# The PSUM destination of the tensor engine's keep-busy transposes in the fused self-attention, cross-attention and feed-forward kernel

A Trainium2 kernel in raw Bass, reviewed for correctness before it was run.

## The reference

~~~python
import numpy as np
import jax
import jax.numpy as jnp
def _softmax(x, axis=-1):
    return jax.nn.softmax(x, axis=axis)
def _gelu(x):
    return jax.nn.gelu(x, approximate=True)
def _silu(x):
    return jax.nn.silu(x)
def _sigmoid(x):
    return jax.nn.sigmoid(x)
def _layernorm(x, axis=-1, eps=1e-05):
    m = jnp.mean(x, axis=axis, keepdims=True)
    v = jnp.var(x, axis=axis, keepdims=True)
    return (x - m) / jnp.sqrt(v + eps)
def _scatter_add(tgt, idx, src, axis=0):
    return tgt.at[idx].add(src)
def _segment_sum(src, seg, n):
    return jax.ops.segment_sum(src, seg, n)
kernel_name = 'mk_xattn_seq_d1_seqx_r4_1e631f'
def setup_inputs(seed: int=0):
    np.random.seed(seed)
    _w = jnp.asarray
    def _rec_inputs():
        import jax
        import jax.numpy as jnp
        _rk = jax.random.key(seed)
        x = 7.22e-05 + 1 * jax.random.normal(jax.random.fold_in(_rk, 1), (32, 256, 256), jnp.float32)
        _lenS = 256 - jax.random.randint(jax.random.fold_in(_rk, 7), (32,), 0, max(1, 256 // 4) + 1, jnp.int32)
        _lenS2 = 256 - jax.random.randint(jax.random.fold_in(_rk, 8), (32,), 0, max(1, 256 // 4) + 1, jnp.int32)
        _ctx_768P = jax.random.normal(jax.random.fold_in(_rk, 11), (32, 16, 192), jnp.float32)
        _ctx_768c = jax.random.dirichlet(jax.random.fold_in(_rk, 511), 0.3 * jnp.ones((16,), jnp.float32), (32, 256))
        _ctx_768t = jnp.einsum('bsk,bkd->bsd', _ctx_768c, _ctx_768P)
        _ctx_768t = _ctx_768t * jax.lax.rsqrt(jnp.mean(jnp.square(_ctx_768t)) + 1e-12) * 0.953939
        ctx_768 = -0.00055796 + 0.999787 * (_ctx_768t + 0.3 * jax.random.normal(jax.random.fold_in(_rk, 611), (32, 256, 192), jnp.float32))
        return (x, ctx_768)
    x, ctx_768 = _rec_inputs()
    def _L0_xattn_setup():
        import jax, jax.numpy as jnp
        import numpy as np
        D_MODEL = 256
        D_COND = 192
        N_HEADS = 16
        D_HEAD = 64
        D_ATTN = N_HEADS * D_HEAD
        D_FF = 4 * D_MODEL
        def _layernorm(x, g, b, eps=1e-05):
            mu = jnp.mean(x, axis=-1, keepdims=True)
            var = jnp.var(x, axis=-1, keepdims=True)
            return (x - mu) * jax.lax.rsqrt(var + eps) * g + b
        def _attention(xq, xkv, wq, wk, wv, wo, bo):
            B, S, _ = xq.shape
            T = xkv.shape[1]
            q = (xq @ wq).reshape(B, S, N_HEADS, D_HEAD)
            k = (xkv @ wk).reshape(B, T, N_HEADS, D_HEAD)
            v = (xkv @ wv).reshape(B, T, N_HEADS, D_HEAD)
            scale = D_HEAD ** (-0.5)
            attn = jnp.einsum('bihd,bjhd->bhij', q, k) * scale
            attn = jax.nn.softmax(attn, axis=-1)
            out = jnp.einsum('bhij,bjhd->bihd', attn, v).reshape(B, S, D_ATTN)
            return out @ wo + bo
        key = jax.random.key(seed)
        ks = jax.random.split(key, 16)
        B, S, T = (8, 256, 64)
        n = jax.random.normal
        inp = {'x': n(ks[0], (B, S, D_MODEL), jnp.float32), 'cond_emb': n(ks[1], (B, T, D_COND), jnp.float32), 'ln1_g': jnp.ones((D_MODEL,), jnp.float32), 'ln1_b': jnp.zeros((D_MODEL,), jnp.float32), 'ln2_g': jnp.ones((D_MODEL,), jnp.float32), 'ln2_b': jnp.zeros((D_MODEL,), jnp.float32), 'ln3_g': jnp.ones((D_MODEL,), jnp.float32), 'ln3_b': jnp.zeros((D_MODEL,), jnp.float32), 'sa_wq': n(ks[2], (D_MODEL, D_ATTN), jnp.float32) * D_MODEL ** (-0.5), 'sa_wk': n(ks[3], (D_MODEL, D_ATTN), jnp.float32) * D_MODEL ** (-0.5), 'sa_wv': n(ks[4], (D_MODEL, D_ATTN), jnp.float32) * D_MODEL ** (-0.5), 'sa_wo': n(ks[5], (D_ATTN, D_MODEL), jnp.float32) * D_ATTN ** (-0.5), 'sa_bo': jnp.zeros((D_MODEL,), jnp.float32), 'ca_wq': n(ks[6], (D_MODEL, D_ATTN), jnp.float32) * D_MODEL ** (-0.5), 'ca_wk': n(ks[7], (D_COND, D_ATTN), jnp.float32) * D_COND ** (-0.5), 'ca_wv': n(ks[8], (D_COND, D_ATTN), jnp.float32) * D_COND ** (-0.5), 'ca_wo': n(ks[9], (D_ATTN, D_MODEL), jnp.float32) * D_ATTN ** (-0.5), 'ca_bo': jnp.zeros((D_MODEL,), jnp.float32), 'ff_w1': n(ks[10], (D_MODEL, 2 * D_FF), jnp.float32) * D_MODEL ** (-0.5), 'ff_b1': jnp.zeros((2 * D_FF,), jnp.float32), 'ff_w2': n(ks[11], (D_FF, D_MODEL), jnp.float32) * D_FF ** (-0.5), 'ff_b2': jnp.zeros((D_MODEL,), jnp.float32)}
        return inp
    _L0_xattn_all = _L0_xattn_setup()
    _L0_xattn_in = {k: v for k, v in _L0_xattn_all.items() if k in ('ln1_g', 'ln1_b', 'ln2_g', 'ln2_b', 'ln3_g', 'ln3_b', 'sa_wq', 'sa_wk', 'sa_wv', 'sa_wo', 'sa_bo', 'ca_wq', 'ca_wk', 'ca_wv', 'ca_wo', 'ca_bo', 'ff_w1', 'ff_b1', 'ff_w2', 'ff_b2')}
    del _L0_xattn_all
    return {'x': x, 'ctx_768': ctx_768, 'L0_xattn_ln1_g': _L0_xattn_in['ln1_g'], 'L0_xattn_ln1_b': _L0_xattn_in['ln1_b'], 'L0_xattn_ln2_g': _L0_xattn_in['ln2_g'], 'L0_xattn_ln2_b': _L0_xattn_in['ln2_b'], 'L0_xattn_ln3_g': _L0_xattn_in['ln3_g'], 'L0_xattn_ln3_b': _L0_xattn_in['ln3_b'], 'L0_xattn_sa_wq': _L0_xattn_in['sa_wq'], 'L0_xattn_sa_wk': _L0_xattn_in['sa_wk'], 'L0_xattn_sa_wv': _L0_xattn_in['sa_wv'], 'L0_xattn_sa_wo': _L0_xattn_in['sa_wo'], 'L0_xattn_sa_bo': _L0_xattn_in['sa_bo'], 'L0_xattn_ca_wq': _L0_xattn_in['ca_wq'], 'L0_xattn_ca_wk': _L0_xattn_in['ca_wk'], 'L0_xattn_ca_wv': _L0_xattn_in['ca_wv'], 'L0_xattn_ca_wo': _L0_xattn_in['ca_wo'], 'L0_xattn_ca_bo': _L0_xattn_in['ca_bo'], 'L0_xattn_ff_w1': _L0_xattn_in['ff_w1'], 'L0_xattn_ff_b1': _L0_xattn_in['ff_b1'], 'L0_xattn_ff_w2': _L0_xattn_in['ff_w2'], 'L0_xattn_ff_b2': _L0_xattn_in['ff_b2']}
def reference(x, ctx_768, L0_xattn_ln1_g, L0_xattn_ln1_b, L0_xattn_ln2_g, L0_xattn_ln2_b, L0_xattn_ln3_g, L0_xattn_ln3_b, L0_xattn_sa_wq, L0_xattn_sa_wk, L0_xattn_sa_wv, L0_xattn_sa_wo, L0_xattn_sa_bo, L0_xattn_ca_wq, L0_xattn_ca_wk, L0_xattn_ca_wv, L0_xattn_ca_wo, L0_xattn_ca_bo, L0_xattn_ff_w1, L0_xattn_ff_b1, L0_xattn_ff_w2, L0_xattn_ff_b2):
    import jax
    import jax.numpy as jnp
    def _L0_xattn_ref(x, cond_emb, ln1_g, ln1_b, ln2_g, ln2_b, ln3_g, ln3_b, sa_wq, sa_wk, sa_wv, sa_wo, sa_bo, ca_wq, ca_wk, ca_wv, ca_wo, ca_bo, ff_w1, ff_b1, ff_w2, ff_b2):
        import jax, jax.numpy as jnp
        import numpy as np
        D_MODEL = 256
        D_COND = 192
        N_HEADS = 16
        D_HEAD = 64
        D_ATTN = N_HEADS * D_HEAD
        D_FF = 4 * D_MODEL
        def _layernorm(x, g, b, eps=1e-05):
            mu = jnp.mean(x, axis=-1, keepdims=True)
            var = jnp.var(x, axis=-1, keepdims=True)
            return (x - mu) * jax.lax.rsqrt(var + eps) * g + b
        def _attention(xq, xkv, wq, wk, wv, wo, bo):
            B, S, _ = xq.shape
            T = xkv.shape[1]
            q = (xq @ wq).reshape(B, S, N_HEADS, D_HEAD)
            k = (xkv @ wk).reshape(B, T, N_HEADS, D_HEAD)
            v = (xkv @ wv).reshape(B, T, N_HEADS, D_HEAD)
            scale = D_HEAD ** (-0.5)
            attn = jnp.einsum('bihd,bjhd->bhij', q, k) * scale
            attn = jax.nn.softmax(attn, axis=-1)
            out = jnp.einsum('bhij,bjhd->bihd', attn, v).reshape(B, S, D_ATTN)
            return out @ wo + bo
        h = _layernorm(x, ln1_g, ln1_b)
        x = _attention(h, h, sa_wq, sa_wk, sa_wv, sa_wo, sa_bo) + x
        h = _layernorm(x, ln2_g, ln2_b)
        x = _attention(h, cond_emb, ca_wq, ca_wk, ca_wv, ca_wo, ca_bo) + x
        h = _layernorm(x, ln3_g, ln3_b)
        p = h @ ff_w1 + ff_b1
        a, gate = (p[..., :D_FF], p[..., D_FF:])
        h = a * jax.nn.gelu(gate, approximate=False) @ ff_w2 + ff_b2
        return h + x
    x = _L0_xattn_ref(x, ctx_768, L0_xattn_ln1_g, L0_xattn_ln1_b, L0_xattn_ln2_g, L0_xattn_ln2_b, L0_xattn_ln3_g, L0_xattn_ln3_b, L0_xattn_sa_wq, L0_xattn_sa_wk, L0_xattn_sa_wv, L0_xattn_sa_wo, L0_xattn_sa_bo, L0_xattn_ca_wq, L0_xattn_ca_wk, L0_xattn_ca_wv, L0_xattn_ca_wo, L0_xattn_ca_bo, L0_xattn_ff_w1, L0_xattn_ff_b1, L0_xattn_ff_w2, L0_xattn_ff_b2)
    return x
_drawn_inputs = setup_inputs
def setup_inputs(seed=0):
    import zlib
    import numpy as np
    out = dict(_drawn_inputs(seed))
    spreads = {'L0_xattn_ln1_g': (1.0, 0.2),
     'L0_xattn_ln1_b': (0.0, 0.1),
     'L0_xattn_ln2_g': (1.0, 0.2),
     'L0_xattn_ln2_b': (0.0, 0.356),
     'L0_xattn_ln3_g': (1.0, 0.2),
     'L0_xattn_ln3_b': (0.0, 0.1),
     'L0_xattn_sa_bo': (0.0, 0.1),
     'L0_xattn_ca_bo': (0.0, 0.1),
     'L0_xattn_ff_b1': (0.0, 0.1),
     'L0_xattn_ff_b2': (0.0, 0.1)}
    factors = {}
    for name, (base, spread) in spreads.items():
        noise = np.random.default_rng([zlib.crc32(name.encode()), seed]).standard_normal(out[name].shape)
        drawn = base * np.exp(spread * noise) if base else spread * noise
        out[name] = jnp.asarray(drawn.astype(out[name].dtype))
    for name, factor in factors.items():
        out[name] = (out[name] * factor).astype(out[name].dtype)
    return out
~~~

## The kernel before

This version failed with a data race:

~~~text
PsumBankConflict: PSUM bank conflict (core 0): DVE READ(unit_ps) and the earlier PE WRITE(unit_ps) both use PSUM bank 7, partitions 0-31, and nothing orders them: the earlier instruction is PE instruction #46 and engine DVE is only synchronized with PE instructions through #32. Two engines may not access one 2048-byte PSUM bank within the same 32-partition quadrant at the same time, reads included and whether or not their bytes overlap (here partitions 0-127 on PE and 0-127 on DVE): the bank is one single-ported RAM per partition and the hardware does not arbitrate. On trn2 the NEFF runs to completion and NRT reports TRAINIUM_NC_ERROR_TYPE_PSUM_COLLISION (NRT_EXEC_COMPLETED_WITH_ERR, code 1004), a colliding read can return corrupted data and a colliding Activation or DVE write is mostly dropped; measured for every pairing of a PE write, an Activation read or write and a DVE read or write in one block, clean across quadrants and across banks. Order the two with a semaphore wait, or put them on different banks. (neuron-cc's scheduler fences such pairs, in a pass concourse does not run; Tile serializes the accesses to each PSUM bank.)
Prior Instruction I-1716 :  PE Matmult out=[dt.float32@unit_ps_set+1536:[[2048, 128], [1, 128]]] in=[dt.float32@ident_set:[[128, 128], [1, 128]], dt.float32@ident_set:[[128, 128], [1, 128]]] start_tensor_calc=True stop_tensor_calc=True is_transpose=True tile_size=(128, 128) tile_position=(0, 0) 
[cut]
~~~

Parts that the change does not touch are left out, as marked.

~~~python
from contextlib import ExitStack
from concourse import mybir
F32 = mybir.dt.float32
F32R = mybir.dt.float32r
ALU = mybir.AluOpType
ACT = mybir.ActivationFunctionType
AX_X = mybir.AxisListType.X
P = 128
D = 256
DK = D // P
S = 256
IT = S // P
H = 16
DH = 64
DA = H * DH
PAIRS = H // 2
HALF = PAIRS // 2
BEGUN = 4
WHOLE = 3
FF_WHOLE = 2
STARTING, TURNING = 6, 4
LOADING, FF_LOADING = 12, 12
LOADS_FROM, FF_LOADS_FROM = 3, 3
WARM, WARM_AGAIN = 28, 14
STEPS = PAIRS // 2
K_BEHIND_Q, QK_APART, QK_RING = 368, 640, 2688
SHIFTED_W1, SHIFTED_W2, SHIFTED_ROWS = 32, 80, 16
RING = 4
BLK = 32
NB = P // BLK
ROWS = 2 * IT
BANKS = 4
MOVES = 16 * NB
STAGES = 3
EPS = 1e-5
SCALE = DH ** -0.5
DFF = 4 * D
FT = DFF // P
WCOLS = 2048
QUARTER = WCOLS // 4
FILL, START, SECOND = ("nxt",), ("cur", "nxt"), ("prv", "cur", "nxt")
STEADY, LAST, DRAIN = ("old", "prv", "cur", "nxt"), ("old", "prv", "cur"), ("old", "prv")
LEFT, RIGHT = slice(0, DH), slice(DH, 2 * DH)
STEP_UNITS = (
# ... lines 45 to 50 left out
ORDER = [user for step in STEP_UNITS for user in step]
BANK_OF = {("qk", 3): 3, ("qk", 4): 2, ("qk", 5): 1, ("wo", 1): 0,
# ... lines 53 to 56 left out
LAST_ATTENDED = (3, 2, 0, 3)
TURNED, DOWN = 2, (1, 3)
# ... lines 59 to 102 left out
PIECES = (("qk", 0), ("qk", 2), ("qk", 4), ("v", 0), ("qk", 6), ("v", 1), ("wo", 0), ("wo", 1))
QUERIES = (0, 1, 2, 4)
OUTPUT = (6, 7)
# ... lines 106 to 117 left out
def block_kernel(nc, x, ctx, ln1_g, ln1_b, ln2_g, ln2_b, ln3_g, ln3_b, sa_wq, sa_wk, sa_wv, sa_wo, sa_bo,
                 ca_wq, ca_wk, ca_wv, ca_wo, ca_bo, ff_w1, ff_b1, ff_w2, ff_b2, out):
    B = x.shape[0]
    DC = ca_wk.shape[0]
    stack = ExitStack()
    with stack:
        def sb(name, shape, dt=F32):
            return stack.enter_context(nc.sbuf_tensor(name, shape, dt))
        def psum(name, shape):
            return stack.enter_context(nc.psum_tensor(name, shape, F32))
        def sem(name):
            return stack.enter_context(nc.semaphore(name))
        x_sa = nc.dram_tensor("x_sa_dram", (B, S, D), F32).ap()
        x_ca = nc.dram_tensor("x_ca_dram", (B, S, D), F32).ap()
        rows_t = nc.dram_tensor("rows_t_dram", (DK, P, S), F32).ap()
        s_ps = psum("s_ps", [P, 2, 2, IT * S])
        unit_ps = psum("unit_ps", [P, BANKS, 2 * S])
        w_hi = sb("w_hi", [P, 4, WCOLS], F32R)
        w_lo = sb("w_lo", [P, 4, WCOLS], F32R)
# ... lines 137 to 140 left out
        out_bias = sb("out_bias", [P, 3, D])
        ident = sb("ident", [P, P])
        neg_half = sb("neg_half", [P, IT])
        eps = sb("eps", [P, IT])
# ... lines 145 to 191 left out
        PARAMS = 16 * 8
# ... lines 193 to 281 left out
        TOTAL = 2 * B
# ... lines 283 to 302 left out
        def attended_bank(b, n):
            return unit_ps[:, LAST_ATTENDED[n] if isinstance(b, int) and b == TOTAL - 1 else bank_of(("a", n)), :]
        w1_v = ff_w1.rearrange("(k p) n -> p k n", p=P)
        ff_weights = (w1_v[:, 0, :], w1_v[:, 1, :], ff_w2.rearrange("(k p) n -> p k n", p=P))
# ... lines 307 to 355 left out
        def _(sp):
# ... lines 357 to 464 left out
                load_piece(i)
            load_norm(sp, 1, ln2_g, ln2_b, param_ld)
            load_norm(sp, 2, ln3_g, ln3_b, param_ld)
            sp.dma_start(b1_col[:], ff_b1.rearrange("(k p) -> p k", p=P),
                         allow_slow_non_contiguous=True).then_inc(param_ld, 16)
            for i, b in enumerate((sa_bo, ca_bo, ff_b2)):
                sp.dma_start(out_bias[:, i, :], b.unsqueeze(0).broadcast_to([P, D])).then_inc(param_ld, 16)
            over_attention(sp, attention_iteration, LOADS_FROM + LOADING, FF_LOADS_FROM + FF_LOADING)
            def iteration(t, parts, _parity):
                if by_blocks(t, parts):
                    store_row_blocks(ff, t + 1, FF_WHOLE)
                if "prv" in parts:
                    sp.wait_ge(ff.y_done, IT * t)
                    sp.dma_start(tiles(out[t - 1]), x_out[:]).then_inc(ff.stored, 16)
                if by_blocks(t, parts):
                    load_rows_transposed(ff, t + 1, FF_WHOLE)
                if "cur" in parts and parts != START:
                    sp.wait_ge(ff.stored, 16 * t)
                    sp.wait_ge(ff.xrb_done, t)
                    sp.dma_start(x_res[:], tiles(x_ca[t])).then_inc(ff.res_ld, 16)
                if rows_ahead(t, parts):
                    load_rows(t + 2, x_ca[t + 2].rearrange("(p i) d -> p i d", i=IT))
            over_batches(sp, B, iteration)
            sp.wait_ge(ff.stored, 16 * B)
        @block.tensor
        def _(pe):
            def three(a_hi, a_lo, b_hi, b_lo):
                return [(a_hi, b_hi), (a_hi, b_lo), (a_lo, b_hi)]
            def product(dst, terms, start=True, stop=True):
                for n, (a, b) in enumerate(terms):
                    last = nc.tensor.matmul(dst, a, b, start=start and n == 0, stop=stop and n == len(terms) - 1)
                return last
            def scores(t, m):
                g = t * PAIRS + m
                r = m % RING
                pe.wait_ge(at.qk_lo, g + 1)
                at_least(pe, at.exp_done, g - 1)
                for it in range(IT):
                    rows = slice(it * P, (it + 1) * P)
                    for n, (q, k) in enumerate(((qk_hi, qk_hi), (qk_hi, qk_lo), (qk_lo, qk_hi))):
                        for hd, part in enumerate((LEFT, RIGHT)):
                            last = nc.tensor.matmul(s_ps[:, m % 2, hd, it * S:(it + 1) * S], q[r][part, 0, rows],
                                                    k[r][part, 1, :], start=n == 0, stop=n == 2)
                last.then_inc(at.s_full, 1)
            def attend(b, n, home):
                o = attended_bank(b, n)
                pe.wait_ge(*landed(b, n, home))
                pe.wait_ge(at.v_done, 4 * b + (2 if n < STEPS // 2 else 4))
                for i in range(2):
                    p = pT[:, n, :, i, :].rearrange("p a (j h i c) -> p j h i a c", j=IT, h=2, i=IT)
                    for jt in range(IT):
                        for hd, part in enumerate((LEFT, RIGHT)):
                            last = nc.tensor.matmul(o[part, i * S:(i + 1) * S], v_f[:, jt, 2 * (2 * n + i) + hd, :],
                                                    p[:, jt, hd], start=jt == 0, stop=jt == IT - 1)
                last.then_inc(at.o_full, 1)
            def projection(slot, cols, side, tokens):
                terms = []
                for k in range(DK):
                    w = slice(k * DA + cols.start, k * DA + cols.stop)
                    if side == 1 and k == DK - 1:
                        terms += [(w_hi[:, slot, w], hT_hi[:, side, k, tokens]), (w_lo[:, slot, w], hT_hi[:, side, k, tokens])]
                    else:
                        terms += three(w_hi[:, slot, w], w_lo[:, slot, w], hT_hi[:, side, k, tokens], hT_lo[:, side, k, tokens])
                return terms
            def project_out(b, half, it, home):
                ph = pass_of(b, home)
                bank = unit_ps[:, bank_of(("wo", half)), :]
                if it == 0:
                    if isinstance(b, int) and b == ph.first:
                        piece_done(pe, ph, ("wo", half))
                    pe.wait_ge(at.a_lo_done, b * STEPS + 2 * half + 2)
                rows = slice(it * P, (it + 1) * P)
                last = product(bank[:, it * D:(it + 1) * D],
                               [term for m in range(half * HALF, (half + 1) * HALF)
                                for term in three(a_hi[:, m, rows], a_lo[:, m, rows], w_hi[:, 3, m * D:(m + 1) * D],
                                                  w_lo[:, 3, m * D:(m + 1) * D])])
                if it == IT - 1:
                    last.then_inc(at.wo_full, 1)
            def queries(b, m, home):
                ph = pass_of(b, home)
                if m == 0:
                    pe.wait_ge(at.x_lo, b + 1)
                if isinstance(b, int) and b == ph.first and m % 2 == 0:
                    piece_done(pe, ph, ("qk", m))
                product(unit_ps[:, bank_of(("qk", m)), 0:S], projection(0, slice(m * P, (m + 1) * P), 0, slice(0, S)))
            def keys(b, m, home):
                ph = pass_of(b, home)
                if m == 0 and ph.has_ctx:
                    pe.wait_ge(at.ctx_lo, 2 * (b - ph.first + 1))
                product(unit_ps[:, bank_of(("qk", m)), S:2 * S],
                        projection(1, slice(m * P, (m + 1) * P), ph.kv, slice(0, S))).then_inc(at.qk_full, 1)
            def run_unit(t, home, unit, part):
                b = batch_of(t, part)
                ph = pass_of(b, home)
                first = isinstance(b, int) and b == ph.first
                bank = unit_ps[:, bank_of(unit), :]
                at.bank_free(pe, t if (unit, part) in ORDER else t - 1, unit)
                if unit[0] == "qk":
                    queries(b, unit[1], home)
                    keys(b, unit[1], home)
                elif unit[0] == "v":
                    _, c, jt = unit
                    if first and jt == 0:
                        piece_done(pe, ph, ("v", c))
                    rows = slice(jt * P, (jt + 1) * P)
                    cols = slice(c * HALF * P, (c + 1) * HALF * P)
                    product(bank, [(h, w) for w, h in projection(2, cols, ph.kv, rows)]).then_inc(at.v_full, 1)
                elif unit[0] == "wo":
                    for it in range(IT):
                        project_out(b, unit[1], it, home)
                elif unit[0] == "a":
                    attend(b, unit[1], home)
                else:
                    pe.wait_ge(at.ln_done, b + 1)
                    for k in range(DK):
                        for it in range(IT):
                            last = nc.tensor.transpose(bank[:, k * S + it * P:k * S + (it + 1) * P],
                                                       x_n[:, it, k * P:(k + 1) * P], ident[:])
                    last.then_inc(at.x_full, 1)
            def hidden(t, m, parity):
                g = t * FT + m
                if m == 0:
                    pe.wait_ge(ff.x_lo, t + 1)
                at_least(pe, ff.hid_done, g - 3)
                for half in range(2):
                    cols = slice(half * DFF + m * P, half * DFF + (m + 1) * P)
                    last = product(s_ps[:, m % 4 // 2, m % 2, half * S:(half + 1) * S],
                                   [term for k in range(DK) for term in three(w_hi[:, k, cols], ff_w1_lo[:, k, cols],
                                                                              ff_rows_hi[:, parity, k, :],
                                                                              ff_rows_lo[:, parity, k, :])])
                last.then_inc(ff.p_full, 1)
            def down(b, m):
                pe.wait_ge(ff.u_lo, b * FT + m + 1)
                if m == 0:
                    at_least(pe, ff.y_done, IT * b)
                for it, bank in enumerate(unit_ps[:, i, :] for i in DOWN):
                    rows = slice(it * P, (it + 1) * P)
                    last = product(bank[:, 0:D], three(hid_hi[:, m, rows], hid_lo[:, m, rows],
                                                       ff_w2_hi[:, m * D:(m + 1) * D], ff_w2_lo[:, m * D:(m + 1) * D]),
                                   start=m == 0, stop=m == FT - 1)
                    if m == FT - 1:
                        last.then_inc(ff.w2_full, 1)
            def transpose_rows(b, bank):
                pe.wait_ge(ff.ln_done, b + 1)
                for k in range(DK):
                    for it in range(IT):
                        last = nc.tensor.transpose(bank[:, k * S + it * P:k * S + (it + 1) * P],
                                                   x_n[:, it, k * P:(k + 1) * P], ident[:])
                last.then_inc(ff.x_full, 1)
            def end_attention():
                last = TOTAL - 1
                pe.wait_ge(at.wo_done, 2 * last - 1)
                for it in range(IT):
                    project_out(last, 0, it, ca)
                pe.wait_ge(ff_lo_done, 2)
                for m in range(BEGUN - 1):
                    hidden(0, m, 0)
                attend(last, 3, ca)
                hidden(0, BEGUN - 1, 0)
                for it in range(IT):
                    project_out(last, 1, it, ca)
            def begin_end(t):
                at.bank_free(pe, t + 1, ("wo", 1))
                for it in range(IT):
                    project_out(t - 1, 1, it, ca)
                pe.wait_ge(at.exp_done, TOTAL * PAIRS)
                transpose_rows(0, s_ps[:, 1, 1, :])
                pe.wait_ge(at.v_done, 4 * t + 4)
                attend(t, 0, ca)
                attend(t, 1, ca)
                pe.wait_ge(at.wo_done, 2 * t)
                attend(t, 2, ca)
            def attention_iteration(t, parts, home):
                if parts == DRAIN:
                    end_attention()
                    return
                for n in range(STEPS):
                    if "cur" in parts:
                        scores(t, 2 * n)
                        scores(t, 2 * n + 1)
                    units = units_of(t, n, parts)
                    if n == 3 and "prv" in parts and "nxt" in parts:
                        if by_tensor(t + 1):
                            run_unit(t, home, ("wo", 0), "prv")
                        for m in range(3):
                            at.bank_free(pe, t, ("qk", m))
                            queries(t + 1, m, home)
                        for m in range(3):
                            keys(t + 1, m, home)
                        if not by_tensor(t + 1):
                            run_unit(t, home, ("wo", 0), "prv")
                    else:
                        for unit, part in units:
                            run_unit(t, home, unit, part)
                    if n == 2 and parts == FILL:
                        keep_busy(WARM_AGAIN)
                    if n == 3 and parts == LAST:
                        begin_end(t)
            def keep_busy(times):
                for _ in range(times):
                    nc.tensor.transpose(unit_ps[:, 3, 0:P], ident[:], ident[:])
            pe.wait_ge(const_ready, 4)
            keep_busy(WARM)
            over_attention(pe, attention_iteration)
            def iteration(t, parts, parity):
                for m in range(FT):
                    if "cur" in parts and not (parts == START and m < BEGUN):
                        hidden(t, m, parity)
                    if m == BEGUN + 1 and parts == START:
                        pe.wait_ge(at.wo_done, 2 * TOTAL)
                        transpose_rows(1, unit_ps[:, TURNED, :])
                    if m < 2 and "prv" in parts:
                        down(t - 1, m + FT - 2)
                    if m == BEGUN and parts == START:
                        pe.wait_ge(at.wo_done, 2 * TOTAL - 1)
                        pe.wait_ge(ff_w2_split, 1)
                    if "cur" in parts:
                        for d in {4: (0,), 5: (1,), 6: (2, 3), 7: (4, 5)}.get(m, ()) if parts == START else (m - 2,) if m >= 2 else ():
                            down(t, d)
            over_batches(pe, B, iteration)
        @block.scalar
        def _(act):
            def split_piece(p):
                i = p % len(PIECES)
                act.wait_ge(piece_ld[i], 16 * (2 if p >= len(PIECES) and i in OUTPUT else len(columns(PIECES[i])[0])))
                if p >= len(PIECES):
                    act.wait_ge(ca_ld, 16 * 16)
                    kind, j = PIECES[i]
                    if kind == "qk":
                        act.wait_ge(at.qk_full, (B - 1) * PAIRS + j + 2)
                    elif kind == "v":
                        act.wait_ge(at.v_full, 4 * (B - 1) + 2 * j + 2)
                    else:
                        act.wait_ge(at.wo_full, 2 * (B - 1) + j + 1)
                for slot in columns(PIECES[i])[0]:
                    op = nc.scalar.activation(columns_of(w_hi, PIECES[i], slot), columns_of(w_stage, PIECES[i], slot % STAGES), ACT.Copy,
                                              scale=SCALE if p < len(PIECES) and slot == 0 else 1.0)
                op.then_inc(w_hi_done, 1)
            def split_ff_weight(k):
                act.wait_ge(ff_ld[k], 16 * 4)
                nc.scalar.activation(ff_w2_hi if k == DK else w_hi[:, k, :], w_stage[:, k, :], ACT.Copy).then_inc(ff_hi_done, 1)
            def load_rows(sems, ph, b):
                at_least(act, sems.ln_done, b)
                if sems is ff:
                    act.wait_ge(at.ln_done, TOTAL)
                    act.wait_ge(at.stored, 16 * (B + 1))
                elif ph is ca:
                    act.wait_ge(at.stored, 16 * (b - B + 1))
                rows = ph.x_in[0 if sems is ff else b - ph.first]
                whole = sems is ff or by_tensor(b)
                act.dma_start(x_ln[:], tiles(rows) if whole else rows.rearrange("(p i) d -> p i d", i=IT)).then_inc(sems.x_ld, 16)
            def normalise(sems, b):
                act.wait_ge(sems.x_ld, 16 * (b + 1))
                act.wait_ge(sems.rstd_ready, b + 1)
                whole = sems is ff or by_tensor(b)
                if whole:
                    at_least(act, sems.x_full, b)
                else:
                    act.wait_ge(at.x_full, WHOLE)
                    at_least(act, at.row_blocks, b - WHOLE)
                for it in range(IT):
                    op = nc.scalar.activation(shuffled(x_n[:, it, :]) if whole else x_n[:, it, :],
                                              straight(x_ln[:, it, :]) if whole else x_ln[:, it, :], ACT.Identity,
                                              bias=ln_shift[:, it:it + 1], scale=rstd[:, it:it + 1])
                op.then_inc(sems.ln_done, 1)
            def scale_rows(b, home):
                g = pass_of(b, home).norm
                act.wait_ge(at.rows_ld, 16 * (b - WHOLE + 1))
                if isinstance(b, int) and b == ca.first:
                    act.wait_ge(rows_scaled, 2)
                act.wait_ge(at.x_lo, b)
                for k in range(DK):
                    op = nc.scalar.activation(hT[:, k, :].rearrange("p (q r i) -> p q i r", q=NB, i=IT),
                                              rows_in[:, k, :].rearrange("p (q i r) -> p q i r", q=NB, i=IT),
                                              ACT.Identity, bias=ln_bias[:, g, k:k + 1], scale=ln_gain[:, g, k:k + 1])
                op.then_inc(at.h_done, 1)
            def exponentials(t, m):
                act.wait_ge(at.max_done, t * PAIRS + m + 1)
                at_least(act, at.blocks_done, t * PAIRS + m - 1)
                for r in range(ROWS):
                    scored = s_ps[:, m % 2, r // IT, r % IT * S:(r % IT + 1) * S]
                    op = nc.scalar.activation(probs[:, m % 2, r, :].rearrange("p (j b c) -> p j b c", j=IT, c=BLK),
                                              scored.rearrange("p (j c b) -> p j b c", j=IT, c=BLK),
                                              ACT.Exp, bias=neg_max[:, m % RING, r:r + 1],
                                              accum_out=row_sum[:, m % RING, r:r + 1])
                op.then_inc(at.exp_done, 1)
            def attended_hi(b, n):
                act.wait_ge(at.o_full, b * STEPS + n + 1)
                if n % 2 == 0:
                    at_least(act, at.wo_full, 2 * b - 2 + n // 2 + 1)
                nc.scalar.copy(a_hi[:, 2 * n:2 * n + 2, :],
                               attended_bank(b, n).rearrange("p (i s) -> p i s", i=2)).then_inc(at.a_hi_done, 1)
            def split_rows(b, free):
                if free:
                    at_least(act, at.qk_full, b * PAIRS)
                else:
                    at_least(act, at.v_full, 4 * b)
                act.wait_ge(at.h_done, b + 1)
                nc.scalar.copy(hT_hi[:, 0, :, :], hT[:]).then_inc(at.x_hi, 1)
            def split_context(b):
                at_least(act, at.v_full, 4 * b)
                act.wait_ge(at.ctx_ld, 16 * (b - ca.first + 1))
                at_least(act, at.ctx_lo, 2 * (b - ca.first))
                nc.scalar.copy(hT_hi[:, 1, :, :], ctx_in[:]).then_inc(at.ctx_hi, 1)
            def split_unit(t, unit, part):
                b = batch_of(t, part)
                bank = unit_ps[:, bank_of(unit), :]
                if unit[0] == "qk":
                    act.wait_ge(at.qk_full, b * PAIRS + unit[1] + 1)
                    nc.scalar.copy(qk_hi[unit[1] % RING],
                                   bank.rearrange("p (a s) -> p a s", a=2)).then_inc(at.qk_hi, 1)
                elif unit[0] == "v":
                    _, c, jt = unit
                    act.wait_ge(at.v_full, 4 * b + 2 * c + jt + 1)
                    at_least(act, at.o_full, b * STEPS - 2 + 2 * c)
                    nc.scalar.copy(v_f[:, jt, c * PAIRS:(c + 1) * PAIRS, :],
                                   bank.rearrange("p (h d) -> p h d", d=DH)).then_inc(at.v_done, 1)
            def gelu(t, m):
                g = t * FT + m
                act.wait_ge(ff.p_full, g + 1)
                at_least(act, ff.hid_done, g - 1)
                nc.scalar.activation(gate[:, m % 2, :], s_ps[:, m % 4 // 2, m % 2, S:2 * S], ACT.Gelu,
                                     bias=b1_col[:, FT + m:FT + m + 1]).then_inc(ff.gate_done, 1)
            def hidden_hi(t, m):
                act.wait_ge(ff.hid_done, t * FT + m + 1)
                nc.scalar.copy(hid_hi[:, m, :], hid[:, m % 2, :]).then_inc(ff.u_hi, 1)
            def rows_hi(b, side):
                act.wait_ge(ff.h_done, b + 1)
                nc.scalar.copy(ff_rows_hi[:, side, :, :], hT[:]).then_inc(ff.x_hi, 1)
            def end_attention():
                last = TOTAL - 1
                rows_hi(0, 0)
                attended_hi(last, 1)
                attended_hi(last, 2)
                split_ff_weight(2)
                act.wait_ge(param_ld, PARAMS)
                gelu(0, 0)
                gelu(0, 1)
                hidden_hi(0, 0)
                attended_hi(last, 3)
            def attention_iteration(t, parts, home):
                if parts == DRAIN:
                    end_attention()
                    return
                for sems, ph, b, s, _ in norms(t, parts, home):
                    if s < 2 and parts != FILL:
                        load_rows(sems, ph, b)
                in_context = parts != FILL and pass_of(t, home).has_ctx
                to_context = "nxt" in parts and pass_of(t + 1, home).has_ctx
                def apply_norms(n):
                    for sems, _, b, _, m in norms(t, parts, home):
                        if n == m:
                            if sems is ff:
                                act.wait_ge(at.row_blocks, TOTAL - WHOLE)
                            normalise(sems, b)
                for n in range(STEPS):
                    evacuated = [user for user in units_of(t, n, parts) if user[0][0] in ("qk", "v")]
                    early = evacuated[:{0: 2 if parts == START else 1, 1: 1, 2: 1, 3: 2}[n]]
                    late = evacuated[len(early):]
                    if late and late[0][0] == ("qk", 7) and late[1][0] == ("v", 0, 0):
                        late[:2] = late[1::-1]
                    if n == 2 and parts == STEADY:
                        apply_norms(1)
                    if n == 3 and parts == FILL:
                        split_rows(t + 1, False)
                    for p in hi_first(t, n):
                        split_piece(p)
                    if n == 3 and parts == LAST:
                        act.wait_ge(at.qk_full, TOTAL * PAIRS)
                        split_ff_weight(0)
                    if "cur" in parts:
                        exponentials(t, 2 * n)
                    if n == 1 and "prv" in parts:
                        attended_hi(t - 1, 0)
                    for user in early:
                        split_unit(t, *user)
                    if "cur" in parts:
                        exponentials(t, 2 * n + 1)
                    if n == 1 and "prv" in parts:
                        for k in range(1, STEPS):
                            attended_hi(t - 1, k)
                    for user in late:
                        if user[0] == ("v", 1, 1) and "nxt" in parts and not in_context:
                            split_rows(t + 1, False)
                        if user[0] == ("v", 1, 0 if in_context else 1) and to_context:
                            split_context(t + 1)
                        split_unit(t, *user)
                        if user[0] == ("qk", 5) and blocks_next(t, parts):
                            scale_rows(t + 1, home)
                        if user[0] == ("qk", 7) and in_context and "nxt" in parts:
                            split_rows(t + 1, True)
                    if parts not in (SECOND, STEADY):
                        apply_norms(n)
                    if n == 2 and parts == SECOND:
                        apply_norms(1)
                    for sems, ph, b, s, _ in norms(t, parts, home):
                        if n == 1 and s == 2:
                            load_rows(sems, ph, b)
                    for p in hi_last(t, n):
                        split_piece(p)
                    if n == 3 and parts == LAST:
# ... lines 866 to 884 left out
        def _(dve):
# ... lines 886 to 938 left out
            def qk_remainders(b, m):
                dve.wait_ge(at.qk_hi, b * PAIRS + m + 1)
                nc.vector.tensor_tensor(qk_lo[m % RING],
                                        unit_ps[:, bank_of(("qk", m)), :].rearrange("p (a s) -> p a s", a=2),
                                        f32(qk_hi[m % RING]), ALU.subtract).then_inc(at.qk_lo, 1)
            def scale_inputs(b, home):
                dve.wait_ge(at.x_full, b + 1)
                at_least(dve, at.x_lo, b)
                for k in range(DK):
                    op = scale_shift(pass_of(b, home), k, unit_ps[:, bank_of(("x",)), k * S:(k + 1) * S])
                op.then_inc(at.h_done, 1)
            def x_remainder(b):
# ... lines 951 to 955 left out
            def project_out(b, half):
# ... lines 957 to 962 left out
                other = x_out if half else x_rb
                nc.vector.tensor_tensor(x_out[:], unit_ps[:, bank_of(("wo", half)), :].rearrange("p (i d) -> p i d", d=D),
                                        other[:], ALU.add).then_inc(at.wo_done, 1)
            def gated(t, m):
# ... lines 967 to 1085 left out
            def iteration(t, parts, parity):
                for m in range(FT):
# ... lines 1088 to 1097 left out
                    if m == 1 and "prv" in parts:
                        dve.wait_ge(ff.xrb_done, t)
                        for it, bank in enumerate(unit_ps[:, b, :] for b in DOWN):
                            dve.wait_ge(ff.w2_full, IT * (t - 1) + it + 1)
                            nc.vector.tensor_tensor(x_out[:, it, :], bank[:, 0:D], x_rb[:, it, :], ALU.add).then_inc(ff.y_done, 1)
                    if m == BEGUN + 1 and parts == START:
                        scale_transposed(1, unit_ps[:, TURNED, :])
                    if m == FT - 4 and by_blocks(t, parts):
                        scale_rows(t + 1)
# ... lines 1107 to 1114 left out
        def _(pool):
            nc.gpsimd.memset(neg_half[:], -0.5).then_inc(const_ready, 1)
            nc.gpsimd.memset(eps[:], EPS).then_inc(const_ready, 1)
            nc.gpsimd.memset(zero[:], 0.0).then_inc(const_ready, 1)
            nc.gpsimd.memset(ident[:], 0.0).then_inc(ident_zero, 1)
            pool.wait_ge(ident_zero, 1)
            nc.gpsimd.affine_select(out=ident[:], in_=ident[:], compare_op=ALU.not_equal, fill=1.0, base=0,
                                    pattern=[[-1, P]], channel_multiplier=1).then_inc(const_ready, 1)
            pool.wait_ge(const_ready, 4)
# ... lines 1124 to 1199 left out
_INS = ["x", "ctx_768"] + ["L0_xattn_" + n for n in (
    "ln1_g ln1_b ln2_g ln2_b ln3_g ln3_b sa_wq sa_wk sa_wv sa_wo sa_bo ca_wq ca_wk ca_wv ca_wo ca_bo "
    "ff_w1 ff_b1 ff_w2 ff_b2").split()]
_BY_BLOCK = "ln1_g ln1_b ln2_g ln2_b ln3_g ln3_b sa_wq sa_wk sa_wv ca_wq ff_w1".split()
def kernel(**inputs):
# ... lines 1205 to 1210 left out
    for name in _INS:
# ... lines 1212 to 1219 left out
        args.append(nc.dram_tensor(f"in_{name}_dram", a.shape, _mybir.dt.from_np(a.dtype), kind="ExternalInput").ap())
    shape = arrays["in_x_dram"].shape
    args.append(nc.dram_tensor("out_dram", shape, F32, kind="ExternalOutput").ap())
# ... lines 1223 to 1226 left out
~~~

## The change

The kernel runs a whole transformer block in hand-synchronised Bass, with four rotating PSUM banks in `unit_ps` for projections, attention outputs and transposed rows. While the pipeline fills, `keep_busy` issues identity transposes whose results nobody reads, so that TensorE stays active and its clock gate stays open. The edit sends those results to bank 1 of `unit_ps` in place of bank 3. Bank 3 is then left to the first batch's transposed rows while VectorE reads them.

~~~diff
--- before.py
+++ after.py
@@ -661,9 +661,9 @@
                     if n == 3 and parts == LAST:
                         begin_end(t)
             def keep_busy(times):
                 for _ in range(times):
-                    nc.tensor.transpose(unit_ps[:, 3, 0:P], ident[:], ident[:])
+                    nc.tensor.transpose(unit_ps[:, 1, 0:P], ident[:], ident[:])
             pe.wait_ge(const_ready, 4)
             keep_busy(WARM)
             over_attention(pe, attention_iteration)
             def iteration(t, parts, parity):
~~~

## The check

The check is the build for the chip, then a run in the instruction-level simulator with its race detector on. The run must end, and the outputs must be finite and agree with the reference within bounds. The ways it can end:

A. it passes
B. a data race: two accesses to the same memory (SBUF, PSUM or DRAM) that nothing orders, a PSUM bank conflict among them
C. a semaphore race: a wait that different increments can meet, or an increment or clear that is not ordered with a wait and can change what the wait sees
D. deadlock or hang: instructions wait on each other for ever, whether the build finds the cycle, the simulator stops, or the run times out
E. NaN or inf turns up in an output or on the way
F. wrong values: finite, but they differ from the reference by more than the check allows
G. a read of memory that was never written or still holds another tile's data, or an access out of bounds
H. the build refuses the kernel: no space, an operand or instruction that the hardware rules do not allow, or a check of the builder such as low-precision accumulation
I. the chip stops the program with an error

## The review, before the run

**What the old message identifies.** `s_ps` is `[P, 2, 2, 512]` fp32, which is four banks (0-3), so `unit_ps` holds banks 4-7. Offset 1536 is 3 × 512, which is `unit_ps` bank 3, physical bank 7.

The PE count is `WARM` 28, then four transposes of the `("x",)` unit (2 `k` × 2 `it`, #29-#32), then `WARM_AGAIN` 14 (#33-#46). PE #32 is the one that carries `last.then_inc(at.x_full, 1)`. PE #46 is the last dummy of the second burst.

The DVE reader, synchronised through exactly #32, is therefore `scale_inputs`. It waits `at.x_full` and reads `unit_ps[:, bank_of(("x",)), ...]`, so `("x",)` sits in bank 3. The second burst writes the bank that DVE reads, and nothing orders the two. The PSUM page of the Trainium skill says that engines must be kept apart by bank and quadrant, not by address, so a whole bank of distance is the right remedy.

**Bank 1 before and during the bursts.** The arithmetic 28 + 4 + 14 = 46 leaves no room for another PE matmul or transpose before the second burst ends. Before that point the only PE semaphore increment is `x_full`. ACT's and DVE's visible reads of `unit_ps` wait on `qk_full`, `qk_hi`, `v_full`, `o_full`, `x_full` or a later signal. Only `x_full` can have fired, and its reader uses bank 3. No reader can be in bank 1 while either burst writes it.

**Bank 1 after the bursts.** The next producer there is a PE unit, behind the dummies in PE program order. Its reader waits on an increment attached to that later matmul, for example `keys(...).then_inc(at.qk_full, 1)`, which covers #46 too. DVE's `qk_remainders` waits on `at.qk_hi`, which follows ACT's wait on `qk_full`. No `bank_free` wait is needed for the dummies, since nothing reads their result.

**Repeated calls.** The PE block is shown whole. `keep_busy` is called once before `over_attention` and once under `n == 2 and parts == FILL`. One continuous run over `TOTAL = 2 * B` batches implies a single fill, so bank 1 is not revisited while it holds live data. The call under `over_attention` is the assumption to watch, because its body is cut.

**End of attention, for bank clashes that the early stop would have hidden.**
- `project_out(last, 0)` waits `wo_done` 2·63 − 1 = 125, which is batch 62's half 0. `LAST_ATTENDED` avoids bank 1, which fits `("wo", 0)` living there.
- `attend(t, 2)` takes bank 0 after `wo_done` ≥ 2t, so batch t−1's half 1 has been read.
- `attend(last, 3)` reuses bank 3 from `attend(t, 0)`. `project_out(last, 0)`, ahead of it on PE, waits `a_lo_done` ≥ 4·last + 2.
- `down` takes banks 1 and 3 after `wo_done` ≥ 127. Row transposes take bank 2 after 128.

**Accumulation state.** A dummy transpose clears bits and writes data in bank 1. Every later group there begins with `start=True` on its first term. The long `down` groups accumulate in banks 1 and 3 with no `keep_busy` between their terms.

**Operands and bounds.** `unit_ps[:, 1, 0:P]` is 128 fp32 columns within one 512-column bank. Input `ident` is ready: `const_ready` ≥ 4 counts three memsets and the `affine_select`, which itself follows `ident_zero`. Shape, dtype and start partition are as before, so the build sees the same kind of instruction.

**Semaphores, deadlock, numerics.** No increment, wait or instruction count changes. The dummy output feeds nothing, and in bank 1 it overwrites nothing that is still to be read, so the dummies do not alter the values.

**Least trusted place.** The cut tables (`STEP_UNITS`, the rest of `BANK_OF`, `bank_free`) deserve the least trust. The old run stopped during the fill, so it does not verify the steady loop, the phase switch or the feed-forward part. Nothing visible there contradicts the bank plan.

Chances: A 86%, B 6%, C 1%, D 2%, E 1%, F 2%, G 1%, H 1%, I 0%.

Forecast: A.

## The result

The version passed the check. It also gave the right result on a Trainium2 chip.

## Why

**The new bank has no reader while the dummies run.** `s_ps` is `[P, 2, 2, IT * S]` in fp32, which is four banks, so `unit_ps` starts at bank 4. The old conflict in bank 7 was therefore `unit_ps` bank 3, and the edit moves the dummies to bank 5.

The counts of the earlier failure fix the moment. `WARM` gives 28 transposes, the `("x",)` unit gives DK × IT = 4, and `WARM_AGAIN` gives 14, together 46. The old message names PE instruction #46 as the unordered writer, with DVE synchronised through #32, which is 28 + 4.

So the reader waited on the increment of the fourth real transpose, `last.then_inc(at.x_full, 1)`. That fits `scale_inputs`, which waits `dve.wait_ge(at.x_full, b + 1)` and reads `unit_ps[:, bank_of(("x",)), ...]`. The burst that followed #32 had no order against that read.

The count leaves no room for another matmul or transpose before #46. Of PE's own signals, only `x_full` can have been raised by then, and the read it releases is in bank 3. Other shown readers of `unit_ps` wait on signals of later matmuls, such as `qk_full`, `v_full` and `o_full`. Bank 1 is then touched by PE alone through both bursts.

**Order after the bursts.** The next use of bank 1 is a PE write, behind the dummies on the same engine. Its reader waits on an increment attached to that later product, for instance `keys(...).then_inc(at.qk_full, 1)`. `BANK_OF` puts `("qk", 5)` in bank 1. ACT's `act.wait_ge(at.qk_full, ...)` therefore covers the dummies, and DVE's `qk_remainders` follows through `at.qk_hi`.

The old first burst shows the same mechanism. It also wrote bank 3, yet it was not the reported conflict, because the increment on #32 covered it. Only the burst after that increment was exposed.

**Accumulation state.** The dummies leave data in bank 1. A later product there opens with `start=start and n == 0`, `attend` opens with `start=jt == 0`, and `down` opens with `start=m == 0`. Each overwrites what it finds, and no dummy falls between the terms of such a group.

**Slips that would have broken it.**
- Keeping the destination in bank 3 is the earlier version, and its run decides that case.
- Putting the second burst after a unit of bank 1 had raised its signal, with no wait on that unit's reader, would repeat the same fault against that reader. This was not run.
- Putting a dummy between a finished product in bank 1 and its read would also overwrite columns 0-127 of the result. This was not run.

**The rest of the kernel.** The earlier run stopped in the fill, so it vouched for nothing later. The pass now covers the steady loop, the change from self-attention to cross-attention, `end_attention` and the feed-forward loop. The diff alters only a destination address, so no semaphore count moved.

**Not settled.** Whether banks 0 or 2 would also have passed was not run. A version with a wait on the reader of the `("x",)` unit before the second burst was not run either. Nothing shown gives the time that the second burst gains.

## On a chip

The simulator pass settles order and values for the run that was made, and the right result on a Trainium2 chip agrees, but neither shows that the dummies raise the clock. The TensorE page of the Trainium skill reports that transpose mode does not count as PE activity in the same way, so whether `keep_busy` opens the clock gate needs a profile.

## The review in hindsight

The forecast was right. The step that decided it was the count "28 + 4 + 14 = 46", which tied the old message to the `("x",)` unit and the second burst. From it followed that "Only `x_full` can have fired, and its reader uses bank 3", which closes bank 1 without the cut bank tables. The next step, that later readers wait on increments attached to later PE work, closed the other side.

The review also went on past the repaired place, to the end of attention and the feed-forward banks, because the early stop could have hidden a second clash. It named what it could not see, the single fill under `over_attention` and the cut tables, as assumptions. The pass found no fault there. No real flaw affects the conclusion.

## What to carry to other kernels

When filler matmuls write to PSUM, treat their destination as a live write: find each engine that may be reading or writing that bank during the burst, even where columns and data do not matter. An increment covers only PE work up to the instruction that carries it, so check filler issued after a signal against the read which that signal releases, and against any result in the filler's own bank that is still to be read. Instruction numbers in a race report can be matched against loop counts to name the exact pair. After a fix to an early conflict, trace the later phases as well, since the first run stopped before them.
